# Transformer block: causal grouped-query attention and a top-2 mixture of experts

A Trainium2 kernel in raw Bass, and a series of changes to it. Each change is traced through the code, then its result is given.

The kernel normalises four chunks of tokens, projects them to queries, keys and values, rotates the queries and keys, runs causal attention, and then a shared expert and two routed experts per token. The Tensor, Vector, Scalar and Pool engines walk one precomputed event list, `ORDER`, and each performs its own part of the events. PSUM banks 0 to 2 form a ring: the Tensor engine raises `ring_ready` when a use is filled, the Vector engine raises `ring_used` when it is drained, and `USE`, `BANK` and `BEFORE` turn list positions into wait counts. Row maxima are split into three bf16 rows that ride in `Qs` against rows of ones in `Ks`, so that `score` subtracts them inside the matmul. Weights and tokens arrive by DMAs on the sync queue, and hand-written semaphores order these loads and the engines.

## The inputs

The reference program's inputs, by name, type and shape:

~~~text
L0_attn_x: float32 [1, 2048, 256]
L0_attn_Wq: float32 [256, 256]
L0_attn_Wk: float32 [64, 256]
L0_attn_Wv: float32 [64, 256]
L0_attn_Wp: float32 [256, 256]
L0_ffn_gate_w: float32 [16, 256]
L0_ffn_w_gate_up: float32 [16, 256, 352]
L0_ffn_w_down: float32 [16, 176, 256]
L0_ffn_shared_gate_up: float32 [256, 704]
L0_ffn_shared_down: float32 [352, 256]
~~~

## The kernel

This version passes the check below. Parts that the changes do not touch are left out, as marked.

~~~python
import math
from contextlib import ExitStack
import concourse.bass as bass
from concourse import mybir
F32 = mybir.dt.float32
BF16 = mybir.dt.bfloat16
I32 = mybir.dt.int32
U32 = mybir.dt.uint32
ALU = mybir.AluOpType
ACT = mybir.ActivationFunctionType
AX = mybir.AxisListType
P = 128
T, C = 2048, 256
NT = T // P
HQ, HK, D = 16, 4, 16
GH = HQ // HK
HALF = D // 2
QKV = (HQ + 2 * HK) * D
KC = C // P
NCH, CT, CW = 4, 4, 512
NP_ = 6
KROW = NP_ * D
MROW = 3
SROW = KROW + MROW
VC = 32
NEG = -1.0e30
EPS = 1e-5
SCALE = D ** -0.5
PSLOT = 3
E, I = 16, 176
TOPK = 2
IH = I // 2
SI = 2 * I
SH = (SI + P - 1) // P
SREST = SI - (SH - 1) * P
SLOTS = (TOPK * T + E * (P - 1)) // P
SLOTS += -SLOTS % 4
RING = 4
CHUNKS = [0, 2, 3, 1]
LAST = NCH - 1
TILES = [CT * c + i for c in CHUNKS for i in range(CT)]
EARLY = 8
MIXED_IN = 5
LATE0 = EARLY + SLOTS
UNITS = [(c, g) for c in CHUNKS for g in range(HK)]
def key_blocks(c):
    return CT * (c + 1)
STEPS = [(u, j) for u, (c, g) in enumerate(UNITS) for j in range(key_blocks(c))]
PIECES = [(u, hh, r, k) for u, (c, g) in enumerate(UNITS) for r in range(CT) for hh in range(GH)
          for k in range(c + 1)]
STEPS_TO = [sum(1 for s in STEPS if s[0] <= u) for u in range(len(UNITS))]
PIECES_TO = [sum(1 for a in PIECES if a[0] <= u) for u in range(len(UNITS))]
DIAG = [m for m, (u, j) in enumerate(STEPS) if j >= CT * UNITS[u][0]]
def attention_order():
    AHEAD, TO_SHIFT, APART = 3.0, 1.0, 0.7
    EACH_FILL = 2.0
# ... lines 57 to 65 left out
    taken = 0
    def take_piece(now):
        nonlocal taken
        order.append(("max", taken))
        taken += 1
        u = PIECES[taken - 1][0]
        if taken == PIECES_TO[u]:
            order.append(("split", u))
            later.append((now + TO_SHIFT, ("shift", u, 0)))
            later.append((now + TO_SHIFT + APART, ("shift", u, 1)))
    def take_maxima(now, ahead, unit):
        nonlocal taken
        left = [(done_to[PIECES_TO[v]] - done_to[taken]) / max(first[v] - AHEAD - now, 1e-3)
                for v in range(unit + 1, len(UNITS)) if PIECES_TO[v] > taken]
        goal = done_to[taken] + max(left, default=0.0) * ahead + carried[0]
        while taken < len(PIECES) and done_to[taken] + work[taken] / 2 < goal and PIECES[taken][0] < unit + DEEP:
            take_piece(now)
        carried[0] = min(goal - done_to[taken], 1.0)
    carried = [0.0]
    def take(u, now):
        order.append(("take", u))
        later.append((now + 1.0, ("turn", u)))
        if u % HK == HK - 1:
            n = u // HK
            for k in range(4):
                later.append((now + 2.0 + k, (("turn_out", "project")[k // 2], n, k % 2)))
            for k, e in enumerate((("stats", n), ("root", n), ("norm", n), ("apply", n), ("turn_x", n, 0),
                                   ("turn_x", n, 1), ("logits", n), ("rank", n))):
                later.append((now + 6.0 + k, e))
    def take_later(upto, must=()):
        for x in sorted(x for x in later if x[0] <= upto or x[1][0:2] == must):
            later.remove(x)
            order.append(x[1])
    now = -100.0
    quota = 0.0
# ... lines 101 to 141 left out
DEEP = 5
NFILL = (HQ + HK) // 2
PREP = 2
ORDER = attention_order()
USES = [e for e in ORDER + [("tokens",)] if e[0] in ("max", "shift", "turn", "turn_out", "project", "turn_x",
                                                    "logits", "places", "tokens")]
RBANKS = 3
RING_END = USES.index(("turn", len(UNITS) - 1))
BANK = {e: n % RBANKS if n < RING_END else 1 + n % 2 for n, e in enumerate(USES)}
USE = {e: n for n, e in enumerate(USES)}
BEFORE = {e: max([0] + [i + 1 for i in range(n) if BANK[USES[i]] == BANK[e]]) for e, n in USE.items()}
def ring_loop(fori, step):
    def straight(t0, t1):
        for t in range(t0, t1):
            step(t, t % RING, t // RING, lambda d, t=t: t + d < SLOTS)
    loops = (SLOTS - 3) // RING - 1
    straight(0, RING)
    with fori(0, loops) as b:
        for q in range(RING):
            step(RING + q + RING * b, q, 1 + b, lambda d: True)
    straight(RING + RING * loops, SLOTS)
def program(nc, x, wqkv, wp, rope, wgate, wgu, wdn, wsgu, wsdn, out):
    with ExitStack() as ctx:
        def sb(name, shape, dt=F32):
            return ctx.enter_context(nc.sbuf_tensor(name, shape, dt))
        def sem(name):
            return ctx.enter_context(nc.semaphore(name))
        ps = ctx.enter_context(nc.psum_tensor("ps", [P, 8, 512], F32))
        SCB, OB = 3, 7
# ... lines 171 to 183 left out
        def piece(n):
            at[0] += n
            return early[:, at[0] - n:at[0]]
        xnT = piece(CT * KC * P).rearrange("p (i k t) -> p i k t", i=CT, k=KC)
        wqkv_sb = piece(KC * QKV).rearrange("p (k n) -> p k n", k=KC)
        PARTW = CT * NP_ * D
# ... lines 190 to 195 left out
        V = sb("V", [P, NT, HK, VC])
# ... lines 197 to 208 left out
        RQ = CT * (HQ + HK) * D
# ... lines 210 to 221 left out
        OT = sb("OT", [P, CW])
# ... lines 223 to 235 left out
        YG = 12
# ... lines 237 to 281 left out
        s_exp = sb("s_exp", [1, SLOTS])
        s_exp_i = sb("s_exp_i", [1, SLOTS], I32)
        xd = nc.dram_tensor("xd", (T, C), F32, kind="Internal").ap()
        ys = nc.dram_tensor("ys", (SLOTS * P, C), F32, kind="Internal").ap()
        x_in = [sem(f"x_in{c}") for c in range(NCH)]
        w_in = sem("w_in")
        consts = sem("consts")
        ones_set = sem("ones_set")
        stats_done = sem("stats_done")
        ln_step = sem("ln_step")
        ln_step2 = sem("ln_step2")
        std_done = sem("std_done")
        xn_ready = sem("xn_ready")
# ... lines 295 to 311 left out
        exp_done = sem("exp_done")
        masked = sem("masked")
        pv_done = sem("pv_done")
        o_copied = sem("o_copied")
        ring_ready = sem("ring_ready")
        ring_used = sem("ring_used")
        rden_ready = sem("rden_ready")
        x2_done = sem("x2_done")
        ffn_w = sem("ffn_w")
        expert_w = sem("expert_w")
        stats2 = sem("stats2")
        var2_ready = sem("var2_ready")
        std2_done = sem("std2_done")
# ... lines 325 to 352 left out
        out_v = out.rearrange("(i p) c -> p i c", p=P)
        xd_v = xd.rearrange("(i p) c -> p i c", p=P)
        RANKS = 2 * CT + 3
        R = RANKS * NCH
        LOG_P = int(math.log2(P))
        GB, UB, TB, DB, XB = SCB, SCB + 2, 7, 0, 1
        @block.sync
        def _(sp):
            for c in range(NCH):
                sp.dma_start(x_sb[:, CT * c:CT * c + CT, :], x_v[:, CT * c:CT * c + CT, :]).then_inc(x_in[c], 16)
                if c == 0:
                    sp.dma_start(wqkv_sb[:, :, :], wqkv).then_inc(w_in, 16)
                    sp.dma_start(rope_sb[:, :, :, :], rope).then_inc(w_in, 16)
            sp.dma_start(wp_sb[:, :, :], wp).then_inc(w_in, 16)
            sp.dma_start(wgate_sb[:, :, :], wgate).then_inc(ffn_w, 16)
            sp.dma_start(wsgu_sb[:, :, :], wsgu).then_inc(ffn_w, 16)
            sp.dma_start(wsdn_sb[:, 0:SH - 1, :], wsdn[0:(SH - 1) * P, :].rearrange("(k p) n -> p k n", p=P)).then_inc(ffn_w, 16)
            sp.dma_start(wsdn_sb[0:SREST, SH - 1, :], wsdn[(SH - 1) * P:, :]).then_inc(ffn_w, 16)
            sp.wait_ge(s_ready, 2 * len(STEPS))
            sp.dma_start(wgu_sb, wgu).then_inc(expert_w, 16)
            sp.dma_start(wdn_sb, wdn).then_inc(expert_w, 16)
            def slot_out(t, q, turn, live):
                sp.wait_ge(y_taken, EARLY + t + 1)
                sp.dma_start(ys[bass.ds(t * P, P), :], yb[:, q, :]).then_inc(y_out[q], 16)
            ring_loop(sp.Fori, slot_out)
            for i in range(0, NT, 2):
                sp.wait_ge(mixed, TOPK * (i + 2))
                j = TILES[i]
                sp.dma_start(out_v[:, j:j + 2, :], x_sb[:, j:j + 2, :]).then_inc(out_done, 16)
            sp.wait_ge(out_done, 16 * NT // 2)
        @block.gpsimd
        def _(pool):
            pool.memset(identf[:, :], 0.0).then_inc(consts, 1)
            pool.memset(identb[:, :], 0.0).then_inc(consts, 1)
            pool.memset(maskq[:, :], 0.0).then_inc(consts, 1)
            pool.memset(V[:, :, :, D:VC], 0.0).then_inc(consts, 1)
            pool.wait_ge(consts, 4)
            pool.affine_select(out=identf[:, :], in_=identf[:, :], compare_op=ALU.not_equal, fill=1.0, base=0,
                               pattern=[[-1, P]], channel_multiplier=1).then_inc(consts, 1)
            pool.affine_select(out=identb[:, :], in_=identb[:, :], compare_op=ALU.not_equal, fill=1.0, base=0,
                               pattern=[[-1, P]], channel_multiplier=1).then_inc(consts, 1)
            pool.affine_select(out=maskq[:, CW - P:CW], in_=maskq[:, CW - P:CW], compare_op=ALU.is_ge, fill=NEG,
                               base=0, pattern=[[-1, P]], channel_multiplier=1).then_inc(consts, 1)
            pool.memset(V[:, :, :, D:D + 1], 1.0).then_inc(consts, 1)
            pool.iota(iota_e[:, :], pattern=[[1, E]], base=0, channel_multiplier=0,
                      allow_small_or_imprecise_dtypes=True).then_inc(consts, 1)
            pool.iota(iota_s[:, :], pattern=[[1, SLOTS]], base=0, channel_multiplier=0,
                      allow_small_or_imprecise_dtypes=True).then_inc(consts, 1)
            pool.memset(onesb[:, :], 1.0).then_inc(consts, 1)
            pool.iota(iota_p[:, :], pattern=[[1, P]], base=0, channel_multiplier=0,
                      allow_small_or_imprecise_dtypes=True).then_inc(consts, 1)
            pool.iota(own_p[:, :], pattern=[[0, 1]], base=0, channel_multiplier=1,
                      allow_small_or_imprecise_dtypes=True).then_inc(consts, 1)
            pool.iota(tile_p[:, :], pattern=[[P, NT]], base=0, channel_multiplier=0,
                      allow_small_or_imprecise_dtypes=True).then_inc(consts, 1)
            pool.wait_ge(consts, 14)
            pool.affine_select(out=before[:, :], in_=onesb[:, :], compare_op=ALU.is_gt, fill=0.0, base=0,
                               pattern=[[1, P]], channel_multiplier=-1).then_inc(consts, 1)
            pool.memset(hots[:, NT, :], 0.0).then_inc(consts, 1)
            pool.memset(csum[:, :, :], 0.0).then_inc(consts, 1)
            for e in ORDER:
                if e[0] == "split":
                    u, b = e[1], e[1] % DEEP
                    pool.wait_ge(neg_ready, u + 1)
                    if u >= DEEP:
                        pool.wait_ge(ring_ready, 1 + USE["shift", u - DEEP, 1])
                    pool.tensor_copy(M3[:, b, :, :, 0], neg[:, b]).then_inc(neg_step, 1)
                    pool.wait_ge(neg_step, 4 * u + 1)
                    pool.tensor_tensor(nd1[:, b], neg[:, b], M3[:, b, :, :, 0], ALU.subtract).then_inc(neg_step, 1)
                    pool.wait_ge(neg_step, 4 * u + 2)
                    pool.tensor_copy(M3[:, b, :, :, 1], nd1[:, b]).then_inc(neg_step, 1)
                    pool.wait_ge(neg_step, 4 * u + 3)
                    pool.tensor_tensor(nd2[:, b], nd1[:, b], M3[:, b, :, :, 1], ALU.subtract).then_inc(neg_step, 1)
                    pool.wait_ge(neg_step, 4 * u + 4)
                    pool.tensor_copy(M3[:, b, :, :, 2], nd2[:, b]).then_inc(m3_ready, 1)
                elif e[0] == "values" and e[2] == 0 and e[1] in DIAG:
                    m = e[1]
                    u, j = STEPS[m]
                    lo = P * (j - CT * UNITS[u][0])
                    pool.wait_ge(exp_done, 2 * m + 2)
                    pr = probs[:, m % PSLOT, :, lo:lo + P]
                    pool.affine_select(out=pr, in_=pr, compare_op=ALU.is_ge, fill=0.0, base=0,
                                       pattern=[[0, GH], [1, P]], channel_multiplier=-1).then_inc(masked, 1)
            pool.wait_ge(xd_out, 16 * NCH)
            pool.wait_ge(tok_ready, 1)
# ... lines 438 to 453 left out
        def _(act):
# ... lines 455 to 503 left out
            def stack_step(c, f):
                if f == 0:
                    if c + 2 < NCH:
                        take_xnT(c + 2)
                    if c + 1 < NCH:
                        values(c + 1)
                        first_part(c + 1, 0)
                if f % 2 == 0:
                    return
                if c + 1 < NCH and f == NFILL - 3:
                    second_parts(c + 1)
                take_stack(c, f)
                if c + 1 < NCH and f in (1, 3):
                    first_part(c + 1, 1 + f // 2)
                if c + 1 < NCH and f == 3:
                    first_part(c + 1, 3)
# ... lines 520 to 522 left out
            def silu(n, b, w):
                act.wait_ge(gu_ready, n + 1)
                if not isinstance(n, int) or n >= 2:
                    act.wait_ge(h_ready, n - 1)
                act.activation(gate_act[:, b, 0:w], ps[:, GB + b, 0:w], ACT.Silu).then_inc(silu_done, 1)
            def take_hidden(n, b, shared=False):
# ... lines 529 to 531 left out
                if shared:
                    full = (SH - 1) * P
                    act.activation(hT[:, b, 0:full], ps[:, TB, 0:full], ACT.Copy).then_inc(ht_full, 1)
                    act.activation(hT[0:SREST, b, full:full + P], ps[0:SREST, TB, full:full + P], ACT.Copy).then_inc(ht_taken, 1)
                else:
                    act.activation(hT[0:IH, b, 0:2 * P], ps[0:IH, TB, 0:2 * P], ACT.Copy).then_inc(ht_taken, 1)
            for e in ORDER:
                if e[0] == "stack":
                    stack_step(e[1], e[2])
                elif e[0] == "up":
                    silu(e[1], e[1] % 2, SI)
                elif e[0] == "gate":
                    take_hidden(e[1], e[1] % 2, True)
                elif e[0] == "take":
                    u = e[1]
                    act.wait_ge(pv_done, STEPS_TO[u])
                    if u:
                        act.wait_ge(ring_ready, 1 + USE["turn", u - 1])
                    act.activation(OT[:, :], ps[:, OB, :], ACT.Copy).then_inc(o_copied, 1)
                elif e[0] == "root":
                    n, c = e[1], CHUNKS[e[1]]
# ... lines 553 to 589 left out
        def _(dve):
            def normalise(c, xsrc):
                t0, t1 = CT * c, CT * c + CT
                s = 7 * c
                dve.wait_ge(x_in[c], 16)
                for i in range(t0, t1):
                    dve.bn_stats(stats[:, i, :], xsrc[:, i, :]).then_inc(stats_done, 1)
                for i in range(t0, t1):
                    dve.wait_ge(stats_done, NT * 0 + 2 * t0 + (i - t0) + 1)
                    dve.bn_aggr(mv[:, i, :], stats[:, i, :]).then_inc(stats_done, 1)
                dve.wait_ge(stats_done, 2 * t1)
                dve.tensor_scalar(var[:, t0:t1], mv[:, t0:t1, 1], EPS, None, ALU.add).then_inc(ln_step, 1)
# ... lines 602 to 612 left out
            def finish_normalise(c, xsrc):
                t0, t1 = CT * c, CT * c + CT
                newton(slice(t0, t1), std_done, c + 1, ln_step2, 5 * c)
                dve.wait_ge(ln_step2, 5 * c + 5)
                for i in range(t0, t1):
                    dve.tensor_scalar(xn[:, i, :], xsrc[:, i, :], mv[:, i, 0:1], rstd[:, i:i + 1],
                                      ALU.subtract, ALU.mult).then_inc(xn_ready, 1)
            def rotate(c, steps=range(5)):
                s = 5 * c
                dst = qk[c % 2]
                src = ps[:, 2:6, 0:(HQ + HK) * D].rearrange("p i (h d) -> p i h d", d=D)
                shape = [P, CT, HQ + HK, HALF]
                a, b = slice(0, HALF), slice(HALF, D)
                products = ((rc, a, a, 0), (rc, b, b, 0), (dst, a, b, 2), (dst, b, a, 1))
                for n in steps:
                    if n == 0:
                        dve.wait_ge(qkv_ps, CT * c + CT)
                        if c:
                            dve.wait_ge(rope_step, s)
                        if c == 0:
                            dve.wait_ge(w_in, 48)
                        if c >= 2:
                            dve.wait_ge(qpart, 2 * CT * (c - 2) + CT)
                            dve.wait_ge(kpart, 3 * CT * (c - 2) + 2 * CT)
                    if n < 4:
                        to, half, of, row = products[n]
                        dve.tensor_tensor(to[:, :, :, half], src[:, :, :, of], rope_sb[:, CT * c:CT * c + CT, row, :]
                                          .unsqueeze(2).to_broadcast(shape), ALU.mult).then_inc(rope_step, 1)
                    else:
                        dve.wait_ge(rope_step, s + 4)
                        dve.tensor_tensor(dst, rc, dst, ALU.add).then_inc(rope_step, 1)
# ... lines 644 to 660 left out
            def take_stack(c, f):
                dve.wait_ge(stack_ps, NFILL * c + f + 1)
                dst = Qs[0:KROW, 2 * f:2 * f + 2] if f < HQ // 2 else Ks[0:KROW, 2 * f - HQ:2 * f - HQ + 2]
                dve.tensor_copy(dst[:, :, CW * c:CW * c + CW],
                                ps[0:KROW, 6, :].bitcast(BF16).rearrange("p (h t) -> p h t", h=2)).then_inc(stack_even, 1)
            normalise(0, x_sb)
            finish_normalise(0, x_sb)
            for c in range(1, NCH):
                normalise(c, x_sb)
            finish_normalise(1, x_sb)
            dve.memset(Ks[KROW:P, :, 0:T - CW], 1.0).then_inc(ones_set, 1)
            rotate(0)
            finish_normalise(2, x_sb)
            dve.wait_ge(rope_step, 5)
            for i in range(CT):
                split_first(0, i)
            rotate(1)
# ... lines 678 to 705 left out
            def places():
                bank = ps[:, BANK["places",], :]
                dve.wait_ge(ring_ready, USE["places",] + 1)
                dve.tensor_scalar(cnt_i[:, :], bank[:, NT * E:(NT + 1) * E], P - 1.0, None, ALU.add).then_inc(places_step, 1)
                dve.wait_ge(places_step, 1)
                dve.tensor_scalar(cnt_t[:, :], cnt_i[:, :], LOG_P, None, ALU.logical_shift_right).then_inc(places_step, 1)
                dve.wait_ge(places_step, 2)
                dve.tensor_copy(tiles[:, :], cnt_t[:, :]).then_inc(places_step, 1)
                dve.tensor_copy(csum[:, 0, 8:], cnt_t[:, :]).then_inc(places_step, 1)
                dve.wait_ge(places_step, 4)
                for n, d in enumerate((1, 2, 4, 8)):
                    a, b = csum[:, n % 2, :], csum[:, (n + 1) % 2, :]
                    dve.tensor_tensor(b[:, 8:], a[:, 8:], a[:, 8 - d:8 - d + E], ALU.add).then_inc(places_step, 1)
                    dve.wait_ge(places_step, 5 + n)
                ends = csum[:, 0, 8:]
                dve.tensor_tensor(base0[:, :], ends, tiles[:, :], ALU.subtract).then_inc(places_step, 1)
                dve.wait_ge(places_step, 9)
                dve.tensor_scalar(base[:, :], base0[:, :], float(P), None, ALU.mult).then_inc(places_step, 1)
                dve.wait_ge(places_step, 10)
                dve.tensor_tensor(where[:, :, :], bank[:, 0:NT * E].rearrange("p (i e) -> p i e", i=NT),
                                  base[:, :].unsqueeze(1).to_broadcast([P, NT, E]), ALU.add).then_inc(places_step, 1)
                dve.wait_ge(places_step, 11)
                for k in range(TOPK):
                    dve.tensor_tensor(wsel[:, k], hot[:, k], where[:, :, :], ALU.mult).then_inc(places_step, 1)
                dve.wait_ge(places_step, 13)
                dve.nop().then_inc(ring_used, 1)
                dve.tensor_reduce(dest[:, :, :], wsel[:, :, :, :], AX.X, ALU.add).then_inc(places_step, 1)
                dve.wait_ge(places_step, 14)
                dve.tensor_copy(dest_i[:, :, :], dest[:, :, :]).then_inc(dest_ready, 1)
                dve.wait_ge(dest_ready, 1)
                dve.tensor_scalar(slot_i[:, :, :], dest_i[:, :, :], LOG_P, None, ALU.logical_shift_right).then_inc(places_step, 1)
                dve.tensor_scalar(pos_i[:, :, :], dest_i[:, :, :], P - 1, None, ALU.bitwise_and).then_inc(places_step, 1)
                dve.wait_ge(places_step, 16)
                dve.tensor_copy(slot_f[:, :, :], slot_i[:, :, :]).then_inc(places_step, 1)
                dve.tensor_copy(pos_f[:, :, :], pos_i[:, :, :]).then_inc(places_step, 1)
                dve.wait_ge(places_step, 18)
# ... lines 742 to 748 left out
            def slot_onehots():
                dve.tensor_tensor(slot_hot[:, :, :], iota_s[:, :].unsqueeze(1).to_broadcast([P, TOPK * NT, SLOTS]),
                                  slot_f[:, :, :].rearrange("p k i -> p (k i)").unsqueeze(2).to_broadcast([P, TOPK * NT, SLOTS]),
                                  ALU.is_equal).then_inc(onehots, 1)
                dve.wait_ge(onehots, 1)
                dve.tensor_scalar(slot_val[:, :, 0:SLOTS], slot_hot[:, :, :], own_p[:, 0:1], None, ALU.mult).then_inc(onehots, 1)
                for k in range(TOPK):
                    dve.tensor_tensor(slot_val[:, k * NT:(k + 1) * NT, SLOTS:], slot_hot[:, k * NT:(k + 1) * NT, :],
                                      tile_p[:, :].unsqueeze(2).to_broadcast([P, NT, SLOTS]), ALU.mult).then_inc(onehots, 1)
            def pos_onehots():
                for n in range(TOPK * NT):
                    k, i = n // NT, n % NT
                    dve.tensor_scalar(pos_hot[:, n, :], iota_p[:, :], pos_f[:, k, i:i + 1], None,
                                      ALU.is_equal).then_inc(onehots, 1)
# ... lines 763 to 783 left out
            def shared_gate(n):
                gate(n, n % 2, ps[:, UB + n % 2, 0:SI])
            def routed_gate(n, b):
                gate(n, b, ps[:, GB + b, I:2 * I])
# ... lines 788 to 791 left out
                dve.tensor_copy(xgT[:, b, :], ps[:, XB + b, 0:KC * P]).then_inc(xt_taken, 1)
            def add_shared(n):
                i = TILES[n] if n < EARLY else TILES[n - SLOTS]
                dve.wait_ge(dn_ready, n + 1)
                dve.tensor_tensor(x_sb[:, i, :], ps[:, DB, 0:C], x_sb[:, i, :], ALU.add).then_inc(y_taken, 1)
            for e in ORDER:
                if e in USE:
                    dve.wait_ge(ring_ready, USE[e] + 1)
                    bank = ps[:, BANK[e], :]
                if e[0] == "stack":
                    stack_step(e[1], e[2])
                elif e[0] == "gate":
                    shared_gate(e[1])
# ... lines 805 to 808 left out
                elif e[0] == "places":
                    places()
                elif e[0] == "slot_onehots":
                    slot_onehots()
                elif e[0] == "pos_onehots":
                    pos_onehots()
                elif e[0] == "ones":
                    dve.wait_ge(stack_odd, NCH * NFILL // 2)
                    dve.wait_ge(stack_even, NCH * NFILL // 2)
                    dve.memset(Ks[KROW:P, :, T - CW:T], 1.0).then_inc(ones_set, 1)
                elif e[0] == "max":
                    n = e[1]
                    u, hh, r, k = PIECES[n]
                    c = UNITS[u][0]
                    w = CW if k < c else P * (r + 1)
                    src = bank[:, 0:w]
                    if k < c:
                        dve.tensor_reduce(part[:, u % DEEP, hh, r, k:k + 1], src, AX.X, ALU.max).then_inc(ring_used, 1)
                    else:
                        if n >= 2:
                            dve.wait_ge(ring_used, USE["max", n - 2] + 1)
                        dve.tensor_tensor_reduce(junk[:, n % 2, 0:w], src, maskq[:, CW - w:CW], 1.0, 3 * NEG, ALU.add,
                                                 ALU.max, part[:, u % DEEP, hh, r, k:k + 1]).then_inc(ring_used, 1)
                elif e[0] == "split":
                    u = e[1]
                    c = UNITS[u][0]
                    dve.wait_ge(ring_used, USE["max", PIECES_TO[u] - 1] + 1)
                    if u >= DEEP:
                        dve.wait_ge(m3_ready, u - DEEP + 1)
                    dve.tensor_reduce(neg[:, u % DEEP], part[:, u % DEEP, :, :, 0:c + 1], AX.X, ALU.max,
                                      negate=True).then_inc(neg_ready, 1)
                elif e[0] == "shift":
                    _, u, h = e
                    c, g = UNITS[u]
                    h0 = GH * g + 2 * h
                    dve.tensor_copy(Qs[KROW:SROW, h0:h0 + 2, CW * c:CW * c + CW],
                                    bank[KROW:SROW, :].bitcast(BF16).rearrange("p (h t) -> p h t", h=2)
                                    ).then_inc(ring_used, 1)
                elif e[0] == "turn":
                    u = e[1]
                    c, g = UNITS[u]
                    o = bank.rearrange("p (i h d) -> p i h d", i=CT, h=GH)
                    if u:
                        dve.wait_ge(ring_used, USE["turn", u - 1] + 1)
                    dve.reciprocal(rden[:, :, :], o[:, :, :, D]).then_inc(rden_ready, 1)
                    dve.wait_ge(rden_ready, u + 1)
                    if g == 0 and u:
                        dve.wait_ge(ring_ready, 1 + USE["turn_out", u // HK - 1, 1])
                    dve.tensor_tensor(
                        attn[:, :, GH * D * g:GH * D * (g + 1)].rearrange("p i (h d) -> p i h d", h=GH), o[:, :, :, 0:D],
                        rden[:, :, :].unsqueeze(3).to_broadcast([P, CT, GH, D]), ALU.mult).then_inc(ring_used, 1)
                elif e[0] == "turn_out":
                    _, n, h = e
                    if n:
                        dve.wait_ge(ring_ready, 1 + USE["project", n - 1, h])
                    dve.tensor_copy(aT[:, 2 * h:2 * h + 2, :, :], bank.rearrange("p (i k t) -> p i k t", i=2, k=KC)
                                    ).then_inc(ring_used, 1)
                elif e[0] == "project":
                    _, n, h = e
# ... lines 868 to 872 left out
                    dve.wait_ge(x2_done, 2 * n + h + 1)
                    dve.nop().then_inc(ring_used, 1)
                elif e[0] == "stats":
                    n, c = e[1], CHUNKS[e[1]]
# ... lines 877 to 892 left out
                elif e[0] == "turn_x":
                    _, n, h = e
                    i = CT * CHUNKS[n] + 2 * h
                    dve.tensor_copy(xT_all[:, i:i + 2, :, :], bank.rearrange("p (i k t) -> p i k t", i=2, k=KC)
                                    ).then_inc(ring_used, 1)
                elif e[0] == "logits":
                    c = CHUNKS[e[1]]
                    dve.wait_ge(consts, 17)
                    dve.tensor_copy(lg[:, CT * c:CT * c + CT, :], bank[:, 0:CT * E].rearrange("p (i e) -> p i e", i=CT)
                                    ).then_inc(ring_used, 1)
                elif e[0] == "rank":
                    n, c = e[1], CHUNKS[e[1]]
                    t = slice(CT * c, CT * c + CT)
                    dve.wait_ge(ring_used, USE["logits", n] + 1)
                    for i in range(CT * c, CT * c + CT):
                        dve.max(top[:, i, :], lg[:, i, :]).then_inc(route, 1)
                    dve.wait_ge(route, RANKS * n + CT)
                    dve.tensor_tensor(lsub[:, t, 0:E], lg[:, t, :], top[:, t, 0:1].to_broadcast([P, CT, E]),
                                      ALU.subtract).then_inc(route, 1)
                    dve.tensor_tensor(lsub[:, t, E:E + 1], top[:, t, 1:2], top[:, t, 0:1], ALU.subtract).then_inc(route, 1)
# ... lines 913 to 919 left out
            for n in range(MIXED_IN, EARLY):
# ... lines 921 to 927 left out
                if n == EARLY - 3:
                    weights()
            def routed(t, q, turn, live):
                n = EARLY + t
                if live(1):
# ... lines 933 to 957 left out
        def _(pe):
            def turn_x(c):
                for h in range(2):
                    pe.wait_ge(xn_ready, CT * c + 2 * h + 2)
# ... lines 962 to 964 left out
                        for k in range(KC):
                            t = pe.transpose(ps[:, h, (2 * i + k) * P:(2 * i + k + 1) * P],
                                             xn[:, CT * c + 2 * h + i, k * P:(k + 1) * P], identf[:, :])
                    t.then_inc(xnT_ps, 1)
            def project_qkv(c, i):
                if i == 0 and c == 0:
                    pe.wait_ge(w_in, 48)
                elif i == 0:
                    pe.wait_ge(v_ready, c)
                    pe.wait_ge(rope_step, 5 * c)
                pe.wait_ge(xnT_ready, 2 * c + i // 2 + 1)
                for k in range(KC):
                    m = pe.matmul(ps[:, 2 + i, 0:QKV], xnT[:, i, k, :], wqkv_sb[:, k, :],
                                  start=(k == 0), stop=(k == KC - 1))
                m.then_inc(qkv_ps, 1)
            def turn_stack(c, f):
# ... lines 981 to 986 left out
                if n >= 2:
                    pe.wait_ge((stack_even, stack_odd)[f % 2], n // 2)
                bank = ps[0:KROW, 6 + f % 2, :].bitcast(BF16)
                for h in range(2):
# ... lines 991 to 1001 left out
            def stack_step(c, f):
                if c + 2 < NCH and f == 0:
                    turn_x(c + 2)
                turn_stack(c, f)
                if c + 2 < NCH and 0 < f <= CT:
                    project_qkv(c + 2, f - 1)
# ... lines 1008 to 1010 left out
            def shared_up(n):
# ... lines 1012 to 1014 left out
                else:
                    pe.wait_ge(exp_done, 2 * len(STEPS))
                for half in range(2):
                    for k in range(KC):
                        m = pe.matmul(ps[:, (GB, UB)[half] + n % 2, 0:SI], xT_all[:, i, k, :],
                                      wsgu_sb[:, k, half * SI:(half + 1) * SI], start=(k == 0), stop=(k == KC - 1))
                m.then_inc(gu_ready, 1)
            def free_bank(e):
                if BEFORE[e]:
                    pe.wait_ge(ring_used, BEFORE[e])
                return ps[:, BANK[e], :]
            def places():
                bank = free_bank(("places",))
                pe.wait_ge(hots_ready, 1)
                pe.wait_ge(consts, 17)
                pe.matmul(bank[:, 0:(NT + 1) * E], before[:, :], hots[:, :, :].rearrange("p i e -> p (i e)"),
                          start=True, stop=False)
                for i in range(NT):
                    t = pe.matmul(bank[:, (i + 1) * E:(NT + 1) * E].rearrange("p (i e) -> p i e", e=E), onesb[:, :],
                                  hots[:, i:i + 1, :].to_broadcast([P, NT - i, E]), start=False, stop=(i == NT - 1))
                t.then_inc(ring_ready, 1)
            def tokens():
                bank = free_bank(("tokens",))
                pe.wait_ge(onehots, 2 + TOPK + TOPK * NT)
                for n in range(TOPK * NT):
                    t = pe.matmul(bank[:, 0:2 * SLOTS], pos_hot[:, n, :], slot_val[:, n, :],
                                  start=(n == 0), stop=(n == TOPK * NT - 1))
                t.then_inc(ring_ready, 1)
            def turn_hidden(n, b, shared=False):
                pe.wait_ge(h_ready, n + 1)
                if not isinstance(n, int) or n >= 1:
                    pe.wait_ge(ht_taken, n)
                for k in range(SH if shared else 2):
                    lo, hi = (k * P, min((k + 1) * P, SI)) if shared else (k * IH, (k + 1) * IH)
                    t = pe.transpose(ps[0:hi - lo, TB, k * P:(k + 1) * P], hidden[:, b, lo:hi], identf[:, :])
                t.then_inc(th_ready, 1)
            def shared_down(n):
                pe.wait_ge(ht_taken, n + 1)
                if n:
                    pe.wait_ge(y_taken, n)
                pe.wait_ge(ht_full, (n if n < EARLY else n - SLOTS) + 1)
                for k in range(SH):
                    rows = P if k < SH - 1 else SREST
                    m = pe.matmul(ps[:, DB, 0:C], hT[0:rows, n % 2, k * P:(k + 1) * P], wsdn_sb[0:rows, k, :],
                                  start=(k == 0), stop=(k == SH - 1))
                m.then_inc(dn_ready, 1)
            for e in ORDER:
# ... lines 1062 to 1065 left out
                elif e[0] == "max":
# ... lines 1067 to 1075 left out
                    pe.matmul(bank[:, 0:w], Qs[0:KROW, GH * g + hh, t:t + P],
                              Ks[0:KROW, g, CW * k:CW * k + w], start=True, stop=True).then_inc(ring_ready, 1)
                elif e[0] == "shift":
                    _, u, h = e
                    pe.wait_ge(m3_ready, u + 1)
                    rows = bank[KROW:SROW, :].bitcast(BF16)
                    for q in range(2):
                        for r in range(CT):
                            t = pe.transpose(rows[:, (CT * q + r) * P:(CT * q + r + 1) * P],
                                             M3[:, u % DEEP, 2 * h + q, r, 0:MROW], identb[:, :])
                    t.then_inc(ring_ready, 1)
                elif e[0] == "score":
                    _, m, h = e
                    u, j = STEPS[m]
                    c, g = UNITS[u]
                    lo = max(0, P * (j - CT * c))
                    if m == 0 and h == 0:
                        pe.wait_ge(ones_set, 2)
                        pe.wait_ge(stack_even, NCH * NFILL // 2)
                        pe.wait_ge(stack_odd, NCH * NFILL // 2)
                    if j == 0 and h == 0:
                        pe.wait_ge(ring_used, USE["shift", u, 1] + 1)
                    if m:
                        pe.wait_ge(exp_done, 2 * (m - 1) + h + 1)
                    for q in range(2):
                        s = pe.matmul(ps[:, SCB + 2 * h + q, lo:CW], Ks[0:SROW, g, P * j:P * j + P],
                                      Qs[0:SROW, GH * g + 2 * h + q, CW * c + lo:CW * (c + 1)], start=True, stop=True)
                    s.then_inc(s_ready, 1)
# ... lines 1104 to 1121 left out
                elif e[0] == "turn":
                    u = e[1]
                    pe.wait_ge(o_copied, u + 1)
                    for i in range(CT):
                        t = pe.transpose(bank[:, i * P:(i + 1) * P], OT[:, i * P:(i + 1) * P], identf[:, :])
                    t.then_inc(ring_ready, 1)
                elif e[0] == "turn_out":
                    _, n, h = e
                    pe.wait_ge(ring_used, 1 + USE["turn", HK * n + HK - 1])
                    for i in range(2):
                        for k in range(KC):
                            t = pe.transpose(bank[:, (2 * i + k) * P:(2 * i + k + 1) * P],
                                             attn[:, 2 * h + i, k * P:(k + 1) * P], identf[:, :])
                    t.then_inc(ring_ready, 1)
                elif e[0] == "project":
                    _, n, h = e
                    pe.wait_ge(ring_used, 1 + USE["turn_out", n, h])
                    for i in range(2):
                        for k in range(KC):
                            t = pe.matmul(bank[:, i * C:(i + 1) * C], aT[:, 2 * h + i, k, :], wp_sb[:, k, :],
                                          start=(i == 0 and k == 0), stop=(k == KC - 1), skip_group_check=True)
                    t.then_inc(ring_ready, 1)
                elif e[0] == "turn_x":
                    _, n, h = e
                    pe.wait_ge(xn2_ready, CT * n + 2 * h + 2)
                    for i in range(2):
                        for k in range(KC):
                            t = pe.transpose(bank[:, (2 * i + k) * P:(2 * i + k + 1) * P],
                                             xn[:, CT * CHUNKS[n] + 2 * h + i, k * P:(k + 1) * P], identf[:, :])
                    t.then_inc(ring_ready, 1)
                elif e[0] == "logits":
                    pe.wait_ge(ring_used, 1 + USE["turn_x", e[1], 1])
                    pe.wait_ge(ffn_w, 64)
                    for i in range(CT):
                        for k in range(KC):
                            t = pe.matmul(bank[:, i * E:(i + 1) * E], xT_all[:, CT * CHUNKS[e[1]] + i, k, :], wgate_sb[:, k, :],
                                          start=(i == 0 and k == 0), stop=(k == KC - 1), skip_group_check=True)
                    t.then_inc(ring_ready, 1)
                elif e[0] == "up":
                    shared_up(e[1])
                elif e[0] == "gate":
                    turn_hidden(e[1], e[1] % 2, True)
                elif e[0] == "down":
                    if e[1] == 0:
                        pe.wait_ge(ring_used, RING_END)
                    shared_down(e[1])
                elif e[0] == "places":
                    places()
            def turn_slot(s, q, turn):
                pe.wait_ge(xg_in[q], 16 * (turn + 1))
                if not isinstance(s, int) or s >= 2:
                    pe.wait_ge(xt_taken, s - 1)
                for k in range(KC):
                    m = pe.transpose(ps[:, XB + q % 2, k * P:(k + 1) * P], xg[:, q, k * P:(k + 1) * P], identf[:, :])
                m.then_inc(xt_ready, 1)
            expert_reg = [pe.alloc_register(f"expert{q}") for q in range(RING)]
            def load_expert(s, q):
                pe.reg_load(expert_reg[q], s_exp_i[0:1, bass.ds(s, 1)])
            def routed_up(s, q, b):
                e = pe.snap(expert_reg[q], min_val=0, max_val=E - 1)
                pe.wait_ge(xt_taken, s + 1)
                pe.wait_ge(h_ready, EARLY + s - 1)
                for k in range(KC):
                    m = pe.matmul(ps[:, GB + b, 0:2 * I], xgT[:, b, k * P:(k + 1) * P],
                                  wgu_sb[:, bass.ds(e, 1), k, :], start=(k == 0), stop=(k == KC - 1))
                m.then_inc(gu_ready, 1)
            tokens()
            for n in range(MIXED_IN, EARLY):
# ... lines 1190 to 1194 left out
                        pe.wait_ge(expert_w, 32)
                        pe.wait_ge(slots_ready, 1)
                        load_expert(0, 0)
                    routed_up(n + 2 - EARLY, n + 2 - EARLY, n % 2)
                    load_expert(n + 3 - EARLY, n + 3 - EARLY)
                if n == EARLY - 3:
                    pe.wait_ge(ring_used, len(USES))
                if n >= EARLY - 3:
                    turn_slot(n + 3 - EARLY, n + 3 - EARLY, 0)
                shared_down(n)
            def routed(t, q, turn, live):
                n = EARLY + t
                turn_hidden(n, q % 2)
# ... lines 1208 to 1245 left out
def kernel(**inputs):
# ... lines 1247 to 1250 left out
    args = {k: nc.dram_tensor(k, v.shape, mybir.dt.from_np(v.dtype), kind="ExternalInput").ap() for k, v in arrays.items()}
    out = nc.dram_tensor("out", (T, C), F32, kind="ExternalOutput").ap()
# ... lines 1253 to 1256 left out
~~~

## The check

Each version is built for the chip and then run in the instruction-level simulator with its race detector on. The run must end, and the outputs must be finite and agree with the reference within bounds. A version can fail by a data race (a PSUM bank conflict among them), a semaphore race, a deadlock, NaN or inf, wrong values, a read of memory that it has not written, or a refusal by the build. The simulator fills memory that was never written with NaN and refuses most reads of bytes that still belong to an earlier tile.

## Change 1, to the kernel above

~~~diff
--- before.py
+++ after.py
@@ -84,14 +84,14 @@
     carried = [0.0]
     def take(u, now):
         order.append(("take", u))
-        later.append((now + 1.0, ("turn", u)))
+        later.append((now + 2.0, ("turn", u)))
         if u % HK == HK - 1:
             n = u // HK
             for k in range(4):
-                later.append((now + 2.0 + k, (("turn_out", "project")[k // 2], n, k % 2)))
+                later.append((now + 3.0 + k, (("turn_out", "project")[k // 2], n, k % 2)))
             for k, e in enumerate((("stats", n), ("root", n), ("norm", n), ("apply", n), ("turn_x", n, 0),
                                    ("turn_x", n, 1), ("logits", n), ("rank", n))):
-                later.append((now + 6.0 + k, e))
+                later.append((now + 7.0 + k, e))
     def take_later(upto, must=()):
         for x in sorted(x for x in later if x[0] <= upto or x[1][0:2] == must):
             later.remove(x)
@@ -285,6 +285,7 @@
         ys = nc.dram_tensor("ys", (SLOTS * P, C), F32, kind="Internal").ap()
         x_in = [sem(f"x_in{c}") for c in range(NCH)]
         w_in = sem("w_in")
+        wp_in = sem("wp_in")
         consts = sem("consts")
         ones_set = sem("ones_set")
         stats_done = sem("stats_done")
@@ -363,7 +364,7 @@
                 if c == 0:
                     sp.dma_start(wqkv_sb[:, :, :], wqkv).then_inc(w_in, 16)
                     sp.dma_start(rope_sb[:, :, :, :], rope).then_inc(w_in, 16)
-            sp.dma_start(wp_sb[:, :, :], wp).then_inc(w_in, 16)
+            sp.dma_start(wp_sb[:, :, :], wp).then_inc(wp_in, 16)
             sp.dma_start(wgate_sb[:, :, :], wgate).then_inc(ffn_w, 16)
             sp.dma_start(wsgu_sb[:, :, :], wsgu).then_inc(ffn_w, 16)
             sp.dma_start(wsdn_sb[:, 0:SH - 1, :], wsdn[0:(SH - 1) * P, :].rearrange("(k p) n -> p k n", p=P)).then_inc(ffn_w, 16)
@@ -410,8 +411,13 @@
                                pattern=[[1, P]], channel_multiplier=-1).then_inc(consts, 1)
             pool.memset(hots[:, NT, :], 0.0).then_inc(consts, 1)
             pool.memset(csum[:, :, :], 0.0).then_inc(consts, 1)
+            pool.memset(Ks[KROW:P, :, 0:T - CW], 1.0).then_inc(ones_set, 1)
             for e in ORDER:
-                if e[0] == "split":
+                if e[0] == "ones":
+                    pool.wait_ge(stack_odd, NCH * NFILL // 2)
+                    pool.wait_ge(stack_even, NCH * NFILL // 2)
+                    pool.memset(Ks[KROW:P, :, T - CW:T], 1.0).then_inc(ones_set, 1)
+                elif e[0] == "split":
                     u, b = e[1], e[1] % DEEP
                     pool.wait_ge(neg_ready, u + 1)
                     if u >= DEEP:
@@ -630,7 +636,7 @@
                         if c:
                             dve.wait_ge(rope_step, s)
                         if c == 0:
-                            dve.wait_ge(w_in, 48)
+                            dve.wait_ge(w_in, 32)
                         if c >= 2:
                             dve.wait_ge(qpart, 2 * CT * (c - 2) + CT)
                             dve.wait_ge(kpart, 3 * CT * (c - 2) + 2 * CT)
@@ -668,7 +674,6 @@
             for c in range(1, NCH):
                 normalise(c, x_sb)
             finish_normalise(1, x_sb)
-            dve.memset(Ks[KROW:P, :, 0:T - CW], 1.0).then_inc(ones_set, 1)
             rotate(0)
             finish_normalise(2, x_sb)
             dve.wait_ge(rope_step, 5)
@@ -812,10 +817,6 @@
                     slot_onehots()
                 elif e[0] == "pos_onehots":
                     pos_onehots()
-                elif e[0] == "ones":
-                    dve.wait_ge(stack_odd, NCH * NFILL // 2)
-                    dve.wait_ge(stack_even, NCH * NFILL // 2)
-                    dve.memset(Ks[KROW:P, :, T - CW:T], 1.0).then_inc(ones_set, 1)
                 elif e[0] == "max":
                     n = e[1]
                     u, hh, r, k = PIECES[n]
@@ -968,7 +969,7 @@
                     t.then_inc(xnT_ps, 1)
             def project_qkv(c, i):
                 if i == 0 and c == 0:
-                    pe.wait_ge(w_in, 48)
+                    pe.wait_ge(w_in, 32)
                 elif i == 0:
                     pe.wait_ge(v_ready, c)
                     pe.wait_ge(rope_step, 5 * c)
@@ -1135,6 +1136,7 @@
                     t.then_inc(ring_ready, 1)
                 elif e[0] == "project":
                     _, n, h = e
+                    pe.wait_ge(wp_in, 16)
                     pe.wait_ge(ring_used, 1 + USE["turn_out", n, h])
                     for i in range(2):
                         for k in range(KC):
~~~

The change moves both `Ks[KROW:P]` memsets from the Vector engine to Pool, gives the `wp` load its own semaphore `wp_in`, and schedules `turn` and its followers one step later. Two things are to be checked: whether Pool's `Ks` memsets are ordered against every other access to those bytes by `ones_set` and the stack waits, and whether `turn` u still precedes `take` u+1 in `ORDER`.

`score` reads `Ks[0:SROW, ...]`, with `SROW` = 99, behind `pe.wait_ge(ones_set, 2)`. The two Pool memsets are now the increments of `ones_set`, and the tail memset waits for 20 on `stack_odd` and on `stack_even`. `max` reads and `take_stack` writes only rows below `KROW` = 96. These accesses to the bytes are ordered.

`turn` u waits for `o_copied` at u + 1, and the Scalar engine refills `OT` only after `act.wait_ge(ring_ready, 1 + USE["turn", u - 1])`. `OT` is therefore guarded wherever `ORDER` puts `turn`.

Pool's last wait before the first `Ks` memset is `pool.wait_ge(consts, 14)`. Increments 15 to 17, ending with `pool.memset(csum[:, :, :], 0.0)`, are not waited for. In the 128-partition `csum` memset Q7 core 6 writes partitions 96 to 111. The `Ks` memset covers 32 partitions from 96, shared out from its own first one, so core 0 writes 96 to 111. The Trainium skill's "GPSIMD Engine Reference" states that consecutive Pool instructions are no barrier between cores. Core 0 can start while core 6 still writes those partitions: a race.

Verdict: it fails with a data race.

Result: the version failed with a data race.

~~~text
RaceCondition: Serialization hazard (Pool instruction with Q7 core 6 writing SBUF partitions 96-111 then Pool instruction with Q7 core 0 writing SBUF partitions 96-111): the earlier instruction is Pool instruction #22 and engine Pool is only synchronized with Pool instructions through #19 when the current instruction issues; two Q7 cores both reading, or both writing, the same 16 SBUF partitions at the same time can corrupt data and hang the Pool engine (seen on trn2 hardware). Make the Pool engine wait for the earlier instruction's completion before it issues the current one.
Earlier instruction:
I-182 :  PL Memset out=[dt.float32@csum_set:[[48, 128], [1, 48]]] mode=Const constant=0  update:S[consts]++1
Current instruction:
[cut]
~~~

## Change 2, to the kernel above

~~~diff
--- before.py
+++ after.py
@@ -630,7 +630,7 @@
                         if c:
                             dve.wait_ge(rope_step, s)
                         if c == 0:
-                            dve.wait_ge(w_in, 48)
+                            dve.wait_ge(w_in, 32)
                         if c >= 2:
                             dve.wait_ge(qpart, 2 * CT * (c - 2) + CT)
                             dve.wait_ge(kpart, 3 * CT * (c - 2) + 2 * CT)
~~~

The change lowers the Vector engine's wait on `w_in` in `rotate(0)` from 48 to 32 and leaves the loads and the Tensor engine's wait as they were. Two things are to be checked: whether the preceding `qkv_ps` wait already orders `rotate(0)` after the full 48 on `w_in`, and whether `rope_sb` has wholly landed at its first read, given that three DMAs increment `w_in`.

`rotate(0)` begins with `dve.wait_ge(qkv_ps, CT * c + CT)`, which at c = 0 asks for 4. `project_qkv` raises `qkv_ps` once per call. A later chunk starts behind `pe.wait_ge(rope_step, 5 * c)`, at least 5, and the first five `rope_step` increments are those of `rotate(0)` itself. The four counts are thus the calls for chunk 0 with i = 0 to 3. The call with i = 0 stands behind `pe.wait_ge(w_in, 48)`, which the diff leaves alone. When the Vector engine gets past `qkv_ps`, `w_in` has already reached 48.

Three DMAs raise `w_in`, those of `wqkv_sb`, `rope_sb` and `wp_sb`, with 16 each, so 48 is the full total. By itself 32 could come from `wqkv_sb` and `wp_sb` with `rope_sb` missing. At 48 no increment is outstanding, so `rope_sb` has wholly landed.

The first product, which reads `rope_sb[:, CT * c:CT * c + CT, row, :]`, is issued after both waits. The lowered value finds the counter at its final count, so the order of load before read is kept.

Verdict: it passes the check.

Result: the version passed the check.

## Change 3, to the kernel above

This one passes the check and is taken as given; later changes start from it.

~~~diff
--- before.py
+++ after.py
@@ -88,10 +88,10 @@
         if u % HK == HK - 1:
             n = u // HK
             for k in range(4):
-                later.append((now + 2.0 + k, (("turn_out", "project")[k // 2], n, k % 2)))
+                later.append((now + 3.0 + k, (("turn_out", "project")[k // 2], n, k % 2)))
             for k, e in enumerate((("stats", n), ("root", n), ("norm", n), ("apply", n), ("turn_x", n, 0),
                                    ("turn_x", n, 1), ("logits", n), ("rank", n))):
-                later.append((now + 6.0 + k, e))
+                later.append((now + 7.0 + k, e))
     def take_later(upto, must=()):
         for x in sorted(x for x in later if x[0] <= upto or x[1][0:2] == must):
             later.remove(x)
~~~

## Change 4, on top of change 3

~~~diff
--- before.py
+++ after.py
@@ -84,7 +84,7 @@
     carried = [0.0]
     def take(u, now):
         order.append(("take", u))
-        later.append((now + 1.0, ("turn", u)))
+        later.append((now + 2.0, ("turn", u)))
         if u % HK == HK - 1:
             n = u // HK
             for k in range(4):
@@ -285,6 +285,7 @@
         ys = nc.dram_tensor("ys", (SLOTS * P, C), F32, kind="Internal").ap()
         x_in = [sem(f"x_in{c}") for c in range(NCH)]
         w_in = sem("w_in")
+        wp_in = sem("wp_in")
         consts = sem("consts")
         ones_set = sem("ones_set")
         stats_done = sem("stats_done")
@@ -363,7 +364,7 @@
                 if c == 0:
                     sp.dma_start(wqkv_sb[:, :, :], wqkv).then_inc(w_in, 16)
                     sp.dma_start(rope_sb[:, :, :, :], rope).then_inc(w_in, 16)
-            sp.dma_start(wp_sb[:, :, :], wp).then_inc(w_in, 16)
+            sp.dma_start(wp_sb[:, :, :], wp).then_inc(wp_in, 16)
             sp.dma_start(wgate_sb[:, :, :], wgate).then_inc(ffn_w, 16)
             sp.dma_start(wsgu_sb[:, :, :], wsgu).then_inc(ffn_w, 16)
             sp.dma_start(wsdn_sb[:, 0:SH - 1, :], wsdn[0:(SH - 1) * P, :].rearrange("(k p) n -> p k n", p=P)).then_inc(ffn_w, 16)
@@ -410,8 +411,19 @@
                                pattern=[[1, P]], channel_multiplier=-1).then_inc(consts, 1)
             pool.memset(hots[:, NT, :], 0.0).then_inc(consts, 1)
             pool.memset(csum[:, :, :], 0.0).then_inc(consts, 1)
+            pool.wait_ge(consts, 17)
+            pool.memset(Ks[KROW:P, :, 0:T - CW], 1.0).then_inc(ones_set, 1)
+            pool.wait_ge(ones_set, 1)
+            splits = 0
             for e in ORDER:
-                if e[0] == "split":
+                if e[0] == "ones":
+                    pool.wait_ge(stack_odd, NCH * NFILL // 2)
+                    pool.wait_ge(stack_even, NCH * NFILL // 2)
+                    if splits:
+                        pool.wait_ge(m3_ready, splits)
+                    pool.memset(Ks[KROW:P, :, T - CW:T], 1.0).then_inc(ones_set, 1)
+                    pool.wait_ge(ones_set, 2)
+                elif e[0] == "split":
                     u, b = e[1], e[1] % DEEP
                     pool.wait_ge(neg_ready, u + 1)
                     if u >= DEEP:
@@ -425,6 +437,7 @@
                     pool.tensor_tensor(nd2[:, b], nd1[:, b], M3[:, b, :, :, 1], ALU.subtract).then_inc(neg_step, 1)
                     pool.wait_ge(neg_step, 4 * u + 4)
                     pool.tensor_copy(M3[:, b, :, :, 2], nd2[:, b]).then_inc(m3_ready, 1)
+                    splits += 1
                 elif e[0] == "values" and e[2] == 0 and e[1] in DIAG:
                     m = e[1]
                     u, j = STEPS[m]
@@ -630,7 +643,7 @@
                         if c:
                             dve.wait_ge(rope_step, s)
                         if c == 0:
-                            dve.wait_ge(w_in, 48)
+                            dve.wait_ge(w_in, 32)
                         if c >= 2:
                             dve.wait_ge(qpart, 2 * CT * (c - 2) + CT)
                             dve.wait_ge(kpart, 3 * CT * (c - 2) + 2 * CT)
@@ -668,7 +681,6 @@
             for c in range(1, NCH):
                 normalise(c, x_sb)
             finish_normalise(1, x_sb)
-            dve.memset(Ks[KROW:P, :, 0:T - CW], 1.0).then_inc(ones_set, 1)
             rotate(0)
             finish_normalise(2, x_sb)
             dve.wait_ge(rope_step, 5)
@@ -968,7 +980,7 @@
                     t.then_inc(xnT_ps, 1)
             def project_qkv(c, i):
                 if i == 0 and c == 0:
-                    pe.wait_ge(w_in, 48)
+                    pe.wait_ge(w_in, 32)
                 elif i == 0:
                     pe.wait_ge(v_ready, c)
                     pe.wait_ge(rope_step, 5 * c)
@@ -1135,6 +1147,7 @@
                     t.then_inc(ring_ready, 1)
                 elif e[0] == "project":
                     _, n, h = e
+                    pe.wait_ge(wp_in, 16)
                     pe.wait_ge(ring_used, 1 + USE["turn_out", n, h])
                     for i in range(2):
                         for k in range(KC):
~~~

The change delays `turn`, puts the `wp` load on a new semaphore `wp_in`, adds two `Ks[KROW:P]` memsets on Pool, and removes the Vector engine's first such memset. Two things are to be checked: whether all writes of `Ks[KROW:P, :, T - CW:T]` across engines are ordered with one another, and whether `ones_set` at 2 means that no `Ks` memset is outstanding when `score` reads.

At the `ones` event Pool now issues `pool.memset(Ks[KROW:P, :, T - CW:T], 1.0)`, and the Vector engine's branch with `dve.memset(Ks[KROW:P, :, T - CW:T], 1.0)` is still there. The Vector engine waits only for 20 on `stack_odd` and 20 on `stack_even`. Pool waits for the same counts and for `m3_ready` at `splits`, which its own copies raise. Those copies follow `neg_ready`, which the Vector engine raised at `split` events ahead of `ones`. Everything of the Vector engine's that Pool waits on is therefore issued before the Vector engine's memset, and neither memset waits for the other: two unordered writes of the same bytes.

`ones_set` now gets three increments, two from Pool and one from the Vector engine. `pe.wait_ge(ones_set, 2)` can pass with one tail memset outstanding, which is a second fault. The write conflict is met first: it exists once both memsets are issued.

Both memsets store 1.0, so on a chip the bytes come out the same; the race detector still refuses unordered writes.

Verdict: it fails with a data race.

Result: the version failed with a data race.

~~~text
RaceCondition: Single-core race (core 0)
WRITE(big) without proper synchronization with prior op WRITE(big) which is DVE instruction #286, but this WRITE is only synchronized with DVE instructions through #279.
Prior Instruction I-2582 : DVE Memset wait:S[stack_even]>=20 out=[dt.bfloat16@big_set+3966464:[[40960, 32], [2048, 4], [1, 512]]] mode=Const constant=16256  update:S[ones_set]++1
Current Instruction I-219 :  PL Memset wait:S[m3_ready]>=3 out=[dt.bfloat16@big_set+3966464:[[40960, 32], [2048, 4], [1, 512]]] mode=Const constant=16256  update:S[ones_set]++1
~~~
